# A change to a kernel

A Trainium2 kernel in raw Bass. Each change is traced through the code before it is run; then its result is given, and at the end why.

## The inputs

From the reference program:

~~~python
kernel_name = 'mk_flamingo_gated_d1_seqx_r8_b4b61e'
~~~

The reference program's inputs, by name, type and shape:

~~~text
x: float32 [16, 128, 128]
ctx_2048: float32 [16, 128, 256]
mask_BxS2_fk1: float32 [16, 128]
g_xattn: float32 [1]
g_ffn: float32 [1]
L0_xattn_W_src: float32 [256, 256]
L0_xattn_b_src: float32 [256]
L0_xattn_W_tgt: float32 [128, 128]
L0_xattn_b_tgt: float32 [128]
L0_xattn_W_out: float32 [128, 256]
L0_xattn_b_out: float32 [128]
L0_ffn_w1: float32 [8, 352, 128]
L0_ffn_w2: float32 [8, 128, 352]
L0_ffn_w3: float32 [8, 352, 128]
L0_ffn_new_w1: float32 [1, 352, 128]
L0_ffn_new_w2: float32 [1, 128, 352]
L0_ffn_new_w3: float32 [1, 352, 128]
L0_ffn_gate_weight: float32 [8, 128]
L0_ffn_new_gate_weight: float32 [1, 128]
L0_ffn_gate_bias: float32 [1]
~~~

## The kernel

This version passes the check below. Parts that the changes do not touch are left out, as marked.

~~~python
from contextlib import ExitStack
import concourse.bass as bass
from concourse import mybir
ALU = mybir.AluOpType
ACT = mybir.ActivationFunctionType
AX = mybir.AxisListType
F32 = mybir.dt.float32
BF16 = mybir.dt.bfloat16
I32 = mybir.dt.int32
P = 128
NB = 16
D = 128
FC = 2
H, HD = 8, 16
HP = 32
UN = 4
NG = NB // UN
GT = UN * P
NE, HID = 9, 352
CH = [(0, 128), (128, 128), (256, 96)]
NC = len(CH)
KH_POOL, KH_DVE = 2, 5
NT = 2 * NB + NE - 1
# ... lines 24 to 29 stand in the diff
LN_EPS = 1e-5
TOP_EPS = 1e-20
KNEE = 8.0
# ... lines 33 to 39 stand in the diff
    with ExitStack() as ctx:
        def sb(name, shape, dt=F32):
            return ctx.enter_context(nc.sbuf_tensor(name, shape, dt))
        def ps(name, shape):
            return ctx.enter_context(nc.psum_tensor(name, shape, F32))
        def sem(name):
            return ctx.enter_context(nc.semaphore(name))
        cst = sb("cst", [P, NCONST])
        at, part = 0, {}
# ... lines 49 to 51 left out
        ident, head_rows, low_first = part["ident"], part["head_rows"], part["low_first"]
        gates, tgates = sb("gates", [P, 2]), sb("tgates", [P, 2])
        w_src = sb("w_src", [P, FC, 2 * D])
        w_tgt = sb("w_tgt", [P, D])
        w_out, w_outg = sb("w_out", [P, 2, D]), sb("w_outg", [P, 2, D])
        b_key, b_qry = sb("b_key", [P, 1]), sb("b_qry", [P, 1])
# ... lines 58 to 66 stand in the diff
        xs = sb("xs", [P, NB, D])
# ... lines 68 to 74 stand in the diff
        vals = sb("vals", [P, NB, D])
        q_cur = sb("q_cur", [P, UN, P])
        v_cur = sb("v_cur", [P, UN, H, HP])
        mx = sb("mx", [P, 2, H])
        shifted, probs = sb("shifted", [P, 2, H, P]), sb("probs", [P, 2, H, P])
        probsT = sb("probsT", [P, 2, H, P])
# ... lines 81 to 103 stand in the diff
        yt = flat[1][:, 2 * NC * P:2 * NC * P + TR * D].rearrange("p (r d) -> p r d", r=TR)
        n13, n2 = NE * 2 * HID, NE * NC * D
# ... lines 106 to 110 left out
        ps_a, ps_b = ps("ps_a", [P, GT]), ps("ps_b", [P, GT])
        bank = [score_ps[:, i // 2, UN * (i % 2):UN * (i % 2) + UN, :] for i in range(4)]
        bank += [pt_ps[:, 0, :, :], pt_ps[:, 1, :, :]]
        bank = [b.rearrange("p a t -> p (a t)") for b in bank] + [ps_a[:, :], ps_b[:, :]]
# ... lines 115 to 121 stand in the diff
        st_out = sem("st_out")
        dve_chain, act_chain, pool_set = sem("dve_chain"), sem("act_chain"), sem("pool_set")
        scaled_w = sem("scaled_w")
        stats1, var1, rstd1, ln1 = sem("stats1"), sem("var1"), sem("rstd1"), sem("ln1")
        xn1_turned, xn1_copied = sem("xn1_turned"), sem("xn1_copied")
        v_mm, k_mm, q_mm, r_mm = sem("v_mm"), sem("k_mm"), sem("q_mm"), sem("r_mm")
        v_done, k_done, q_done, r_done = sem("v_done"), sem("k_done"), sem("q_done"), sem("r_done")
        kh_pool, kh_dve, kh_act, res_done, bias_set = sem("kh_pool"), sem("kh_dve"), sem("kh_act"), sem("res_done"), sem("bias_set")
        cur_set, scores, maxed, shift, prob = sem("cur_set"), sem("scores"), sem("maxed"), sem("shift"), sem("prob")
        pt_a, pt_b, pt_copied, pv, o_copied = sem("pt_a"), sem("pt_b"), sem("pt_copied"), sem("pv"), sem("o_copied")
# ... lines 132 to 155 stand in the diff
            return not isinstance(b, int) or b >= n
        def tile_turns(eng, step):
            for k in range(TR):
# ... lines 159 to 167 left out
        def _(sp):
            sp.dma_start(xs[:, 0:UN, :], x[0:UN].rearrange("b t d -> t b d")).then_inc(ld_x[0], 16)
            sp.dma_start(cst[:], consts).then_inc(ld_first, 16)
            sp.dma_start(w_src[:], w_srcT).then_inc(ld_first, 16)
            sp.dma_start(w_tgt[:], w_tgtT).then_inc(ld_first, 16)
            with sp.Fori(0, NG // 2) as i:
                for r in range(2):
# ... lines 175 to 191 stand in the diff
            for g in range(NG):
                for c in range(2):
                    sp.dma_start(ys[:, c, g * UN:(g + 1) * UN, :], y_tok[:, c, g * UN:(g + 1) * UN, :]).then_inc(ld_y[g], 16)
# ... lines 195 to 199 left out
        def _(act):
# ... lines 201 to 218 left out
            with act.Fori(0, NG // 2) as i:
                for r in range(2):
# ... lines 221 to 223 left out
                    nc.scalar.copy(xn1T[:, r, :], ps_a[:, :]).then_inc(xn1_copied, 1)
                    act.wait_ge(k_done, j + 2)
                    for h in range(KH_DVE, H):
# ... lines 227 to 233 stand in the diff
                        act.wait_ge(pv, b - 1)
                    act.wait_ge(pt_a, b + 1)
                    nc.scalar.copy(probsT[:, q, 0:UN, :], pt_ps[:, 0, :, :]).then_inc(pt_copied, 1)
                    act.wait_ge(pt_b, b + 1)
                    nc.scalar.copy(probsT[:, q, UN:H, :], pt_ps[:, 1, :, :]).then_inc(pt_copied, 1)
# ... lines 239 to 245 stand in the diff
                    if after(b, 2):
                        act.wait_ge(o_mm, b - 1)
                    nc.scalar.copy(updT[:, r % 2, :], ps_b[:, 0:P]).then_inc(u_copied, 1)
                if on(k, 1):
                    b = k - 1
                    act.wait_ge(pv, b + 1)
                    if after(b, 2):
                        act.wait_ge(o_turned, b - 1)
                    nc.scalar.copy(oT[:, (r - 1) % 2, :, :], ps_a[:, 0:2 * P].rearrange("p (a t) -> p a t", a=2)).then_inc(o_copied, 1)
                if on(k, 0):
                    act.wait_ge(shift, k + 1)
# ... lines 257 to 274 stand in the diff
                if has(k, 1):
# ... lines 276 to 286 left out
                if has(k, 0):
# ... lines 288 to 290 left out
                    nc.scalar.copy(xgT[:, r % 2, :], bank[6][:, 0:P]).then_inc(x_copied, 1)
            tile_turns(act, tile)
        @block.gpsimd
# ... lines 294 to 308 stand in the diff
                nc.gpsimd.tensor_tensor(rs1[:, here], ve1[:, here], minus_half[:], ALU.pow).then_inc(rstd1, 1)
            with pool.Fori(0, NG // 2) as i:
                for r in range(2):
                    j = i * 2 + r
                    pool.wait_ge(k_done, j + 2)
                    for h in range(KH_POOL):
                        last = nc.gpsimd.tensor_tensor(kheads[:, h, bass.ds(j * GT, GT)], kT[:, r, :],
                                                       head_rows[:, h:h + 1].to_broadcast([P, GT]), ALU.mult)
                    last.then_inc(kh_pool, 1)
# ... lines 318 to 324 stand in the diff
                    nc.gpsimd.tensor_copy(q_cur[:, r, :], qT[:, bass.ds(k * P, P)])
# ... lines 326 to 355 stand in the diff
                        pool.wait_ge(ids_copied, NT)
                    pool.indirect_dma_start(y_rows[:, :], bass.IndirectOffsetOnAxis(ap=ids[:, place:place + 1], axis=0), yt[:, place, :], None,
                                            bounds_check=last_row, oob_is_err=False).then_inc(st_y[place], 16)
            tile_turns(pool, tile)
        @block.vector
        def _(dve):
            links = [0]
            def link(ins):
                links[0] += 1
# ... lines 365 to 373 stand in the diff
                    nc.vector.bn_stats(st1[:, b, :], xs[:, b, :]).then_inc(stats1, 1)
                dve.wait_ge(stats1, (j + 1) * UN)
                for b in range(j * UN, (j + 1) * UN):
                    last = nc.vector.bn_aggr(mv1[:, b, :], st1[:, b, :])
# ... lines 378 to 380 left out
            with dve.Fori(0, NG // 2) as i:
                for r in range(2):
# ... lines 383 to 401 left out
                    for h in range(KH_POOL, KH_DVE):
                        last = nc.vector.tensor_scalar(kheads[:, h, bass.ds(j * GT, GT)], kT[:, r, :], head_rows[:, h:h + 1], None, ALU.mult)
                    last.then_inc(kh_dve, 1)
                    dve.wait_ge(q_mm, j + 1)
                    nc.vector.scalar_tensor_tensor(qT[:, cols], bank[2], b_qry[:, 0:1], mask_b[:, cols], ALU.add, ALU.mult).then_inc(q_done, 1)
                    dve.wait_ge(r_mm, j + 3)
# ... lines 408 to 415 stand in the diff
                    turned = ps_b[:, 0:2 * P].rearrange("p (h c) -> p h c", h=H)
                    nc.vector.reciprocal(rden[:, q, :], turned[:, :, HD]).then_inc(rdened, 1)
                    dve.wait_ge(rdened, b + 1)
                    if after(b, 2):
                        dve.wait_ge(u_turned, b - 1)
                    nc.vector.tensor_tensor(upd[:, q, :].rearrange("p (h d) -> p h d", h=H), turned[:, :, 0:HD],
                                            rden[:, q, :].unsqueeze(2).to_broadcast([P, H, HD]), ALU.mult).then_inc(normed, 1)
# ... lines 423 to 431 stand in the diff
                    dve.wait_ge(scores, k + 1)
                    nc.vector.tensor_reduce(mx[:, q, :], score_ps[:, q, :, :], AX.X, ALU.max).then_inc(maxed, 1)
                    dve.wait_ge(maxed, k + 1)
                    if after(k, 2):
# ... lines 436 to 441 stand in the diff
                    dve.wait_ge(o_mm, b + 1)
                    if after(b, 2):
                        dve.wait_ge(ln2, b - 1)
                    nc.vector.tensor_tensor(x2[:, q, :], ps_b[:, 2 * P:3 * P], here, ALU.add).then_inc(x2_done, 1)
                    dve.wait_ge(x2_done, b * 3 + 1)
                    nc.vector.bn_stats(st2[:, q, :], x2[:, q, :]).then_inc(x2_done, 1)
                    dve.wait_ge(x2_done, b * 3 + 2)
                    nc.vector.tensor_scalar(here, x2[:, q, :], 1.0, None, ALU.mult).then_inc(x2_kept, 1)
# ... lines 450 to 512 stand in the diff
                if has(k, 2):
# ... lines 514 to 526 left out
                if has(k, 2):
                    t, place = k - 2, (r - 2) % TR
                    turn = i if r >= 2 else i - 1
# ... lines 530 to 535 stand in the diff
                here = slice(g * UN, (g + 1) * UN)
# ... lines 537 to 541 left out
        def _(pe):
            pe.wait_ge(ld_first, 3 * 16)
            pe.wait_ge(scaled_w, 1)
            with pe.Fori(0, NG // 2) as i:
                for r in range(2):
# ... lines 547 to 560 left out
                    for b in range(UN):
                        last = nc.tensor.transpose(ps_a[:, b * P:(b + 1) * P], xn1[:, r, b, :], ident)
# ... lines 563 to 565 left out
                    nc.tensor.matmul(bank[2], w_tgt[:], xn1T[:, r, :], start=True, stop=True).then_inc(q_mm, 1)
                    pe.wait_ge(r_done, j + 1)
# ... lines 568 to 574 stand in the diff
                    if after(k, 2):
                        pe.wait_ge(shift, k - 1)
                    for half in range(2):
                        dst = score_ps[:, q, half * UN:(half + 1) * UN, :]
                        nc.tensor.matmul(dst, q_cur[:, r, :], kheads[:, half * UN:(half + 1) * UN, bass.ds(k * P, P)], start=True, stop=False)
                        last = nc.tensor.matmul(dst, share[:], bias_b[:, bass.ds(k * P, P)].unsqueeze(1).to_broadcast([P, UN, P]),
# ... lines 581 to 590 left out
                if on(k, 1):
                    b, q = k - 1, (r - 1) % 2
                    pe.wait_ge(prob, b + 1)
                    for half, done in enumerate((pt_a, pt_b)):
                        if after(b, 1):
                            pe.wait_ge(pt_copied, b * 2 - 1 + half)
                        for h in range(UN):
                            last = nc.tensor.transpose(pt_ps[:, half, h, :], probs[:, q, half * UN + h, :], ident)
                        last.then_inc(done, 1)
                if on(k, 3):
                    b, q = k - 3, (r - 3) % 2
                    pe.wait_ge(ln2, b + 1)
# ... lines 603 to 609 stand in the diff
                    nc.tensor.transpose(ps_b[:, 0:P], upd[:, q, :], ident).then_inc(u_turned, 1)
                if on(k, 1):
                    b, q, place = k - 1, (r - 1) % 2, (r - 1) % UN
                    if after(b, 2):
                        pe.wait_ge(l_copied, b - 1)
                    for h in range(H):
                        pe.wait_ge(pt_copied, b * 2 + 1 + h // UN) if h % UN == 0 else None
                        row = HP * (h % UN)
                        last = nc.tensor.matmul(ps_a[row:row + HP, (h // UN) * P:(h // UN + 1) * P], v_cur[:, place, h, :], probsT[:, q, h, :],
# ... lines 619 to 649 stand in the diff
            loaded, carried = {}, pe.alloc_register("carried")
            def expert(t, at):
                if at not in loaded:
# ... lines 653 to 700 left out
def kernel(x, ctx_2048, mask_BxS2_fk1, g_xattn, g_ffn, L0_xattn_W_src, L0_xattn_b_src, L0_xattn_W_tgt, L0_xattn_b_tgt,
# ... lines 702 to 713 left out
    parts = {
        "ident": np.eye(P),
        "head_rows": np.arange(P)[:, None] // HD == np.arange(H),
        "low_first": np.arange(NE, 0, -1),
# ... lines 718 to 723 stand in the diff
    arrays = {
        "x": x,
        "ctxT": split(np.asarray(ctx_2048).reshape(NB * P, FC * P).T),
# ... lines 727 to 739 left out
        "gate_b": np.concatenate([np.zeros(NE - 1, np.float32), L0_ffn_gate_bias]),
    }
    arrays = {"in_" + k: np.ascontiguousarray(v) for k, v in arrays.items()}
# ... lines 743 to 749 stand in the diff
    return r.results[0]["out_0"]
~~~

## The check

Each version is built for the chip and then run in the instruction-level simulator with its race detector on. The run must end, and the outputs must be finite and agree with the reference within bounds. A version can fail by a data race, a semaphore race, a deadlock, NaN or inf, wrong values, a read of memory that it has not written, or a refusal by the build. The simulator fills memory that was never written with NaN and refuses most reads of bytes that still belong to an earlier tile.

## Change 1, to the kernel above

~~~diff
--- before.py
+++ after.py
@@ -24,6 +24,7 @@
 TR = 8
 RW = D + 2
 C_ID, C_WEIGHT = D, D + 1
+CAP = NB * P + P
 NOWHERE = 1 << 20
 SCALE = HD ** -0.5
 MASKED = -1.0e30
@@ -33,7 +34,8 @@
 FLOOR = -88.72
 STRETCH = 1024.0
 TAKEN = -1.0e6
-CONSTS = {"ident": P, "head_rows": H, "low_first": NE, "tile_first": NB, "experts_below": NE * NE, "tiles": NT, "rows_below": P}
+CONSTS = {"ident": P, "head_rows": H, "low_first": NE, "tile_first": NB, "experts_below": NE * NE, "tiles": NT, "rows_below": P,
+          "first_rows": NE, "first_ids": 2 * UN, "nowhere": 1}
 NCONST = sum(CONSTS.values())
 def build(nc, x, ctxT, mask, maskT, g2, consts, w_srcT, b_src, w_tgtT, b_tgt, w_outT, b_out,
           w13T, w2T, gateT, gate_b, x_rows, y_rows, out):
@@ -58,9 +60,7 @@
         b_val = sb("b_val", [P, D])
         b_res, b_resg = sb("b_res", [P, D]), sb("b_resg", [P, D])
         mask_t, live_t = sb("mask_t", [P, NB]), sb("live_t", [P, NB])
-        stage = sb("stage", [P, 2, NB, RW])
-        room = stage[:].rearrange("p c b w -> p (c b w)")
-        mask_b = room[:, 0:NB * P]
+        mask_b = sb("mask_b", [P, NB * P])
         bias_b = sb("bias_b", [P, NB * P], BF16)
         share = sb("share", [P, P], BF16)
         minus_half = sb("minus_half", [P, UN])
@@ -68,7 +68,7 @@
         st1, mv1 = sb("st1", [P, NB, 6]), sb("mv1", [P, NB, 2])
         ve1, rs1 = sb("ve1", [P, NB]), sb("rs1", [P, NB])
         xn1, xn1T = sb("xn1", [P, 2, UN, D]), sb("xn1T", [P, 2, GT])
-        ctx_r = room[:, NB * P:NB * P + 2 * FC * GT].rearrange("p (r f t) -> p r f t", r=2, f=FC)
+        ctx_r = sb("ctx_r", [P, 2, FC, GT])
         kT = sb("kT", [P, 2, GT])
         qT = sb("qT", [P, NB * P])
         kheads = sb("kheads", [P, H, NB * P])
@@ -81,23 +81,30 @@
         oT = sb("oT", [P, 2, 2, P])
         rden, upd, updT = sb("rden", [P, 2, H]), sb("upd", [P, 2, D]), sb("updT", [P, 2, P])
         st2, mv2, ve2, rs2 = sb("st2", [P, 2, 6]), sb("mv2", [P, 2, 2]), sb("ve2", [P, 2]), sb("rs2", [P, 2])
-        x2, xn2 = sb("x2", [P, 2, D]), sb("xn2", [P, 2, D])
-        xn2T = sb("xn2T", [P, NB * P])
+        x2, xn2 = sb("x2", [P, 2, D]), sb("xn2", [P, UN, D])
+        xn2T = sb("xn2T", [P, 2, P])
         gate_w, gate_bb = sb("gate_w", [P, NE]), sb("gate_bb", [P, NE])
-        lgT = qT[0:NE, :]
-        z, sig, key, pick = (sb(n, [P, NB, NE]) for n in ("z", "sig", "key", "pick"))
-        one, two, cw = (sb(n, [P, NB, NE]) for n in ("one", "two", "cw"))
-        both = sb("both", [P, NB, NE], BF16)
-        high = sb("high", [P, NB * NE + 1])
-        best, first, total = (sb(n, [P, NB]) for n in ("best", "first", "total"))
+        GZ = UN * NE
+        logits, sigs = sb("logits", [P, 2 * GZ + 1]), sb("sigs", [P, 2 * GZ + 1])
+        key, pick = sb("key", [P, UN, NE]), sb("pick", [P, UN, NE])
+        choices, chosen_of = sb("choices", [P, 2, UN, NE]), sb("chosen_of", [P, 2, UN, NE])
+        both = sb("both", [P, UN, NE], BF16)
+        best, first, total, sel_sig = sb("best", [P, UN]), sb("first", [P, UN]), sb("total", [P, UN]), sb("sel_sig", [P, 2, UN])
+        ranks = sb("ranks", [P, GZ + NE])
         rows_below, ones = sb("rows_below", [P, P], BF16), sb("ones", [P, P], BF16)
-        filled, below = sb("filled", [P, NE, NB]), sb("below", [P, NE, NE])
-        tiles_of, start, end, first_row = (sb(n, [P, NE]) for n in ("tiles_of", "start", "end", "first_row"))
-        slot_f, slot = sb("slot_f", [P, 2, NB]), sb("slot", [P, 2, NB], I32)
+        next_row = sb("next_row", [P, NE])
+        label, slot_f, slot = sb("label", [P, 2, UN, 2]), sb("slot_f", [P, 2, UN]), sb("slot", [P, 2, UN], I32)
+        stage = sb("stage", [P, 2, UN, RW])
+        pad_at = sb("pad_at", [1, NE], I32)
+        count, filled, below = sb("count", [1, NE]), sb("filled", [1, NE, NB]), sb("below", [1, NE, NE])
+        tiles_of, start, end, skip = (sb(n, [1, NE]) for n in ("tiles_of", "start", "end", "skip"))
+        skipped, row_f, row_of = sb("skipped", [1, NT, NE]), sb("row_f", [1, NT]), sb("row_of", [1, NT], I32)
+        ranked_row = sb("ranked_row", [P, UN, NE])
         passed, expert_f = sb("passed", [1, NT, NE]), sb("expert_f", [1, NT])
         expert_of = sb("expert_of", [1, NT], I32)
         pad_row = sb("pad_row", [P, RW])
-        xg, xgT, ids, no_id = sb("xg", [P, TR, RW]), sb("xgT", [P, 2, P]), sb("ids", [P, TR], I32), sb("no_id", [P, 1], I32)
+        ids_in = sb("ids_in", [P, TR], I32)
+        xg, xgT, ids, zero = sb("xg", [P, TR, RW]), sb("xgT", [P, 2, P]), sb("ids", [P, TR], I32), sb("zero", [P, 1], I32)
         flat = [t[:].rearrange("p a h t -> p (a h t)") for t in (shifted, probs)] + [kheads[:].rearrange("p h t -> p (h t)")]
         gated, hid = (flat[0][:, i * 2 * HID:(i + 1) * 2 * HID].rearrange("p (r h) -> p r h", r=2) for i in range(2))
         hidT = flat[1][:, 0:2 * NC * P].rearrange("p (r c t) -> p r c t", r=2, c=NC)
@@ -115,7 +122,8 @@
         ld_first, ld_out, ld_mask, ld_gate = (sem(n) for n in ("ld_first", "ld_out", "ld_mask", "ld_gate"))
         ld_x = [sem(f"ld_x{n}") for n in range(NG)]
         ld_ctx = [sem(f"ld_ctx{n}") for n in range(2)]
-        ld_w13, ld_w2, st_pad, st_rows = sem("ld_w13"), sem("ld_w2"), sem("st_pad"), sem("st_rows")
+        ld_w13, ld_w2, st_pad = sem("ld_w13"), sem("ld_w2"), sem("st_pad")
+        st_rows = [sem(f"st_rows{n}") for n in range(UN)]
         ld_tile = [sem(f"ld_tile{n}") for n in range(TR)]
         st_y = [sem(f"st_y{n}") for n in range(TR)]
         ld_y = [sem(f"ld_y{n}") for n in range(NG)]
@@ -132,24 +140,27 @@
         o_turned, rdened, normed, u_turned, u_copied = (sem(n) for n in ("o_turned", "rdened", "normed", "u_turned", "u_copied"))
         o_mm, x2_done, x2_kept, var2, rstd2, ln2, l_turned, l_copied = (sem(n) for n in (
             "o_mm", "x2_done", "x2_kept", "var2", "rstd2", "ln2", "l_turned", "l_copied"))
-        lg_mm, lg_copied, lg_turned, lg_biased, sig_exp = (sem(n) for n in (
-            "lg_mm", "lg_copied", "lg_turned", "lg_biased", "sig_exp"))
+        lg_mm, lg_kept, lg_ready, sig_exp, route_chain = (sem(n) for n in (
+            "lg_mm", "lg_kept", "lg_ready", "sig_exp", "route_chain"))
         ids_copied = sem("ids_copied")
-        pad_set, staged, ids_set, chosen, ranked, slots_set, table_set = (sem(n) for n in (
-            "pad_set", "staged", "ids_set", "chosen", "ranked", "slots_set", "table_set"))
+        pad_set, staged, chosen, ranked, ranks_kept, label_set, pads_known, rows_known, table_set = (sem(n) for n in (
+            "pad_set", "staged", "chosen", "ranked", "ranks_kept", "label_set", "pads_known", "rows_known", "table_set"))
         x_turned, x_copied, h1_mm, h3_mm, silu_done, hid_done = (sem(n) for n in (
             "x_turned", "x_copied", "h1_mm", "h3_mm", "silu_done", "hid_done"))
         ha_turned, hb_turned, ha_copied, hb_copied, y_mm, y_done, y_added = (sem(n) for n in (
             "ha_turned", "hb_turned", "ha_copied", "hb_copied", "y_mm", "y_done", "y_added"))
         block = ctx.enter_context(nc.Block())
         def turns(eng, step):
-            for k in range(UN):
-                step(k, k)
-            with eng.Fori(1, NG) as g:
+            for k in range(2 * UN):
+                step(k, k % UN, k // UN)
+            with eng.Fori(2, NG) as i:
                 for r in range(UN):
-                    step(g * UN + r, r)
-            for k in range(NB, NB + 3):
-                step(k, k % UN)
+                    step(i * UN + r, r, i)
+            for k in range(NB, NB + 8):
+                step(k, k % UN, k // UN)
+        def routed(k, i, lag):
+            group = i - lag
+            return group if not isinstance(k, int) or 0 <= group < NG else None
         def on(k, lag):
             return not isinstance(k, int) or 0 <= k - lag < NB
         def after(b, n):
@@ -175,17 +186,26 @@
                     sp.wait_ge(r_mm, i * 2 + r + 1)
                     sp.dma_start(ctx_r[:, r, :, :], ctxT[:, :, bass.ds((i * 2 + r) * GT, GT)]).then_inc(ld_ctx[r], 16)
             sp.wait_ge(pad_set, 2)
-            sp.dma_start(x_rows.rearrange("(n p) w -> p n w", p=P), pad_row[:].unsqueeze(1).to_broadcast([P, NT, RW])).then_inc(st_pad, 16)
+            sp.dma_start(x_rows[NE * CAP:NE * CAP + P], pad_row[:]).then_inc(st_pad, 16)
             sp.wait_ge(scores, NB)
             sp.dma_start(w13, w13T.rearrange("e p a b -> p e a b")).then_inc(ld_w13, 16)
             sp.dma_start(w2, w2T.rearrange("e p a b -> p e a b")).then_inc(ld_w2, 16)
-            sp.wait_ge(st_rows, 2 * NB * 16)
+            sp.wait_ge(pads_known, 1)
+            for e in range(NE):
+                at = sp.value_load(pad_at[0:1, e:e + 1], min_val=e * CAP, max_val=e * CAP + NB * P)
+                sp.dma_start(x_rows[bass.ds(at, P), :], pad_row[:]).then_inc(st_pad, 16)
+            sp.wait_ge(rows_known, 1)
+            sp.wait_ge(st_pad, (NE + 1) * 16)
+            for p in range(UN):
+                sp.wait_ge(st_rows[p], NG * 32 + 1)
             for r in range(TR):
-                sp.dma_start(xg[:, r, :], x_rows[r * P:(r + 1) * P]).then_inc(ld_tile[r], 16)
+                row = sp.value_load(row_of[0:1, r:r + 1], min_val=0, max_val=NE * CAP)
+                sp.dma_start(xg[:, r, :], x_rows[bass.ds(row, P), :]).then_inc(ld_tile[r], 16)
             with sp.Fori(1, NT // TR) as i:
                 for r in range(TR):
                     sp.wait_ge(st_y[r], i * 16)
-                    sp.dma_start(xg[:, r, :], x_rows[bass.ds((i * TR + r) * P, P)]).then_inc(ld_tile[r], 16)
+                    row = sp.value_load(row_of[0:1, bass.ds(i * TR + r, 1)], min_val=0, max_val=NE * CAP)
+                    sp.dma_start(xg[:, r, :], x_rows[bass.ds(row, P), :]).then_inc(ld_tile[r], 16)
             for r in range(TR):
                 sp.wait_ge(st_y[r], (NT // TR) * 16)
             y_tok = y_rows.rearrange("(c b t) d -> t c b d", c=2, t=P)
@@ -227,7 +247,7 @@
                         last = nc.scalar.activation(kheads[:, h, bass.ds(j * GT, GT)], kT[:, r, :], ACT.Copy,
                                                     scale=head_rows[:, h:h + 1])
                     last.then_inc(kh_act, 1)
-            def step(k, r):
+            def step(k, r, i):
                 if on(k, 1):
                     b, q = k - 1, (r - 1) % 2
                     if after(b, 2):
@@ -239,7 +259,9 @@
                 if on(k, 3):
                     b = k - 3
                     act.wait_ge(l_turned, b + 1)
-                    nc.scalar.copy(xn2T[:, bass.ds(b * P, P)], ps_a[:, 0:P]).then_inc(l_copied, 1)
+                    if after(b, 2):
+                        act.wait_ge(lg_mm, b - 1)
+                    nc.scalar.copy(xn2T[:, (r - 3) % 2, :], ps_a[:, 0:P]).then_inc(l_copied, 1)
                 if on(k, 2):
                     b = k - 2
                     act.wait_ge(u_turned, b + 1)
@@ -257,18 +279,19 @@
                     if after(k, 2):
                         act.wait_ge(pt_b, k - 1)
                     nc.scalar.activation(probs[:, r % 2, :, :], shifted[:, r % 2, :, :], ACT.Exp, scale=SCALE).then_inc(prob, 1)
-                if on(k, 3):
-                    b = k - 3
+                if r == 2 and routed(k, i, 1) is not None:
+                    g = routed(k, i, 1)
+                    act.wait_ge(lg_ready, g + 1)
+                    if not isinstance(g, int) or g >= 1:
+                        act.wait_ge(label_set, g * UN - 2)
+                    nc.scalar.activation(sigs[:], logits[:], ACT.Exp, scale=-1.0).then_inc(sig_exp, 1)
+                if on(k, 6):
+                    b, place = k - 6, (r - 6) % UN
                     act.wait_ge(ln2, b + 1)
-                    nc.scalar.copy(stage[:, :, bass.ds(b, 1), 0:D].rearrange("p c o d -> p (c o) d"),
-                                   xn2[:, (r - 3) % 2, :].unsqueeze(1).to_broadcast([P, 2, D])).then_inc(staged, 1)
+                    g = i - 2 if r < 2 else i - 1
+                    act.wait_ge(st_rows[place], g * 32 + 1)
+                    nc.scalar.copy(stage[:, :, place, 0:D], xn2[:, place, :].unsqueeze(1).to_broadcast([P, 2, D])).then_inc(staged, 1)
             turns(act, step)
-            for g in range(NG):
-                act.wait_ge(lg_mm, g + 1)
-                nc.scalar.copy(lgT[:, g * GT:(g + 1) * GT], bank[g][0:NE, :]).then_inc(lg_copied, 1)
-            act.wait_ge(lg_biased, 2)
-            nc.scalar.activation(sig[:], z[:], ACT.Exp, scale=-1.0).then_inc(sig_exp, 1)
-            nc.scalar.activation(high[:], high[:], ACT.Exp, scale=-1.0).then_inc(sig_exp, 1)
             nc.scalar.preload_act_table(ACT.Silu)
             act.wait_ge(table_set, 1)
             def tile(k, r, i):
@@ -294,15 +317,15 @@
         def _(pool):
             nc.gpsimd.memset(minus_half[:], -0.5)
             nc.gpsimd.memset(share[:], 1.0 / P)
-            nc.gpsimd.memset(no_id[:], 0)
+            nc.gpsimd.memset(zero[:], 0)
             nc.gpsimd.memset(ones[:], 1.0)
             nc.gpsimd.memset(pad_row[:], 0.0).then_inc(pad_set, 1)
             pool.wait_ge(pad_set, 1)
-            nc.gpsimd.iota(pad_row[:, C_ID:C_ID + 1].bitcast(I32), pattern=[[0, 1]], base=NOWHERE, channel_multiplier=1).then_inc(pad_set, 1)
             nc.gpsimd.memset(v_cur[:], 0.0).then_inc(pool_set, 1)
             pool.wait_ge(pool_set, 1)
             pool.wait_ge(ld_first, 3 * 16)
             pool.wait_ge(scaled_w, 2)
+            nc.gpsimd.tensor_copy(pad_row[:, C_ID:C_ID + 1], part["nowhere"]).then_inc(pad_set, 1)
             for j in range(NG):
                 here = slice(j * UN, (j + 1) * UN)
                 pool.wait_ge(var1, j + 1)
@@ -318,7 +341,7 @@
                     pool.wait_ge(r_done, j + 2)
                     here = xs[:, bass.ds(j * UN, UN), :]
                     nc.gpsimd.tensor_tensor(here, here, b_resg[:].unsqueeze(1).to_broadcast([P, UN, D]), ALU.add).then_inc(res_done, 1)
-            def step(k, r):
+            def step(k, r, i):
                 if on(k, 0):
                     if after(k, UN):
                         pool.wait_ge(pv, k - UN + 1)
@@ -326,30 +349,30 @@
                     nc.gpsimd.tensor_tensor(v_cur[:, r, :, 0:HD], vals[:, bass.ds(k, 1), :].rearrange("p o (h d) -> p (o h) d", h=H),
                                             mask_t[:, bass.ds(k, 1)].unsqueeze(1).to_broadcast([P, H, HD]), ALU.mult)
                     nc.gpsimd.tensor_copy(v_cur[:, r, :, HD:HD + 1], live_t[:, bass.ds(k, 1)].unsqueeze(1).to_broadcast([P, H, 1])).then_inc(cur_set, 1)
+                g = routed(k, i, 2) if r >= 1 else None
+                places = {1: (0,), 2: (1,), 3: (2, 3)}[r] if g is not None else ()
+                if places:
+                    pool.wait_ge(label_set, g * UN + places[-1] + 2)
                 if on(k, 3):
                     b, q = k - 3, (r - 3) % 2
                     pool.wait_ge(var2, b + 1)
                     nc.gpsimd.tensor_tensor(rs2[:, q:q + 1], ve2[:, q:q + 1], minus_half[:, 0:1], ALU.pow).then_inc(rstd2, 1)
+                for p in places:
+                    for c in range(2):
+                        pool.indirect_dma_start(x_rows[:, :], bass.IndirectOffsetOnAxis(ap=slot[:, c, p:p + 1], axis=0), stage[:, c, p, :], None,
+                                                bounds_check=last_slot, oob_is_err=False).then_inc(st_rows[p], 16)
             pool.wait_ge(v_done, NG + 1)
             pool.wait_ge(q_done, NG + 1)
             pool.wait_ge(bias_set, 2)
+            last_slot = pool.to_reg(NE * CAP - 1)
             turns(pool, step)
-            pool.wait_ge(staged, NB)
-            nc.gpsimd.iota(stage[:, :, :, C_ID:C_ID + 1].bitcast(I32).rearrange("p c b o -> p (c b o)"), pattern=[[P, 2 * NB]], base=0, channel_multiplier=1).then_inc(ids_set, 1)
-            pool.wait_ge(ids_set, 1)
-            pool.wait_ge(st_pad, 16)
-            pool.wait_ge(slots_set, 2)
-            for c in range(2):
-                for b in range(NB):
-                    pool.indirect_dma_start(x_rows[:, :], bass.IndirectOffsetOnAxis(ap=slot[:, c, b:b + 1], axis=0), stage[:, c, b, :], None,
-                                            bounds_check=NT * P - 1, oob_is_err=False).then_inc(st_rows, 16)
             last_row = pool.to_reg(2 * NB * P - 1)
             def tile(k, r, i):
                 if has(k, 0):
                     if has(k, 1):
                         pool.wait_ge(ids_copied, k)
                     pool.wait_ge(y_done, k + 1)
-                    nc.gpsimd.tensor_tensor(ids[:, r:r + 1], xg[:, r, C_ID:C_ID + 1].bitcast(I32), no_id[:], ALU.add).then_inc(ids_copied, 1)
+                    nc.gpsimd.tensor_tensor(ids[:, r:r + 1], ids_in[:, r:r + 1], zero[:], ALU.add).then_inc(ids_copied, 1)
                 if has(k, 1):
                     place = (r - 1) % TR
                     if isinstance(k, int) and k == NT:
@@ -365,9 +388,9 @@
                 ins.then_inc(dve_chain, 1)
                 dve.wait_ge(dve_chain, links[0])
             for s, places in ((v_done, 1), (k_done, 1), (q_done, 1), (r_done, 1), (xn1_copied, 1), (kh_pool, 2), (kh_act, 2),
-                              ):
+                              (label_set, 1), *((s, 1) for s in st_rows)):
                 dve.sem_inc(s, places)
-            nc.vector.memset(high[:, NB * NE:NB * NE + 1], KNEE).then_inc(r_mm, 2)
+            nc.vector.memset(logits[:, 2 * GZ:2 * GZ + 1], KNEE).then_inc(r_mm, 2)
             for j in range(NG):
                 dve.wait_ge(ld_x[j], 16)
                 for b in range(j * UN, (j + 1) * UN):
@@ -408,8 +431,72 @@
                     nc.vector.tensor_tensor(xs[:, here, :], bank[3].rearrange("p (b d) -> p b d", b=UN), xs[:, here, :], ALU.add).then_inc(r_done, 1)
             nc.vector.tensor_scalar(bias_b[:], mask_b[:], 0.0, MASKED, ALU.is_equal, ALU.mult).then_inc(bias_set, 1)
             nc.vector.tensor_copy(rows_below[:], part["rows_below"])
+            nc.vector.tensor_copy(next_row[:], part["first_rows"])
+            nc.vector.tensor_copy(label[:, :, :, 0], part["first_ids"].rearrange("p (c b) -> p c b", c=2))
             nc.vector.tensor_scalar(live_t[:], mask_t[:], 0.0, None, ALU.not_equal).then_inc(bias_set, 1)
-            def step(k, r):
+            route_links = {}
+            LINKS = {"clamp": 1, "choose": 15, "place": 9}
+            def route_link(g, stage_name, ins):
+                route_links[stage_name] = route_links.get(stage_name, 0) + 1
+                before = sum(n for name, n in LINKS.items() if list(LINKS).index(name) < list(LINKS).index(stage_name))
+                ins.then_inc(route_chain, 1)
+                dve.wait_ge(route_chain, g * sum(LINKS.values()) + before + route_links[stage_name])
+            high = logits[:, GZ:2 * GZ].rearrange("p (b e) -> p b e", b=UN)
+            high_sig = sigs[:, GZ:2 * GZ].rearrange("p (b e) -> p b e", b=UN)
+            def wide(v):
+                return v[:].unsqueeze(2).to_broadcast([P, UN, NE])
+            def clamp(g):
+                route_links.clear()
+                dve.wait_ge(lg_kept, g * UN + UN)
+                z = logits[:, 0:GZ]
+                nc.vector.tensor_scalar(logits[:, GZ:2 * GZ], z, KNEE, None, ALU.max).then_inc(lg_ready, 1)
+                route_link(g, "clamp", nc.vector.tensor_scalar(key[:].rearrange("p b e -> p (b e)"), z, FLOOR, KNEE, ALU.max, ALU.min))
+                assert route_links["clamp"] == LINKS["clamp"]
+            def choose(g):
+                route_links.clear()
+                def then(ins):
+                    route_link(g, "choose", ins)
+                dve.wait_ge(sig_exp, g + 1)
+                then(nc.vector.tensor_scalar(sigs[:], sigs[:], 1.0, None, ALU.add))
+                then(nc.vector.reciprocal(sigs[:], sigs[:]))
+                then(nc.vector.tensor_scalar(high_sig, high_sig, sigs[:, 2 * GZ:2 * GZ + 1], STRETCH, ALU.subtract, ALU.mult))
+                then(nc.vector.tensor_tensor(key[:], key[:], high_sig, ALU.add))
+                for c in range(2):
+                    then(nc.vector.tensor_reduce(best[:], key[:], AX.X, ALU.max))
+                    then(nc.vector.tensor_tensor(pick[:], key[:], wide(best), ALU.is_equal))
+                    then(nc.vector.tensor_tensor(pick[:], pick[:], low_first.unsqueeze(1).to_broadcast([P, UN, NE]), ALU.mult))
+                    then(nc.vector.tensor_reduce(first[:], pick[:], AX.X, ALU.max))
+                    then(nc.vector.tensor_tensor(choices[:, c, :, :], pick[:], wide(first), ALU.is_equal))
+                    if c == 0:
+                        then(nc.vector.scalar_tensor_tensor(key[:], choices[:, c, :, :], TAKEN, key[:], ALU.mult, ALU.add))
+                assert route_links["choose"] == LINKS["choose"]
+                if not isinstance(g, int) or g >= 1:
+                    dve.wait_ge(ranked, g)
+                nc.vector.tensor_tensor(both[:], choices[:, 0, :, :], choices[:, 1, :, :], ALU.add).then_inc(chosen, 1)
+            def place_rows(g):
+                route_links.clear()
+                def then(ins):
+                    route_link(g, "place", ins)
+                def of_choices(v):
+                    return v.unsqueeze(1).to_broadcast([P, 2, GZ])
+                flat_choices, flat_of = (t[:].rearrange("p c b e -> p c (b e)") for t in (choices, chosen_of))
+                dve.wait_ge(chosen, g + 1)
+                dve.wait_ge(ranks_kept, g + 1)
+                dve.wait_ge(label_set, g * UN + 1)
+                then(nc.vector.tensor_tensor(flat_of, flat_choices, of_choices(sigs[:, 0:GZ]), ALU.mult))
+                then(nc.vector.tensor_reduce(sel_sig[:], chosen_of[:], AX.X, ALU.add))
+                then(nc.vector.tensor_tensor(total[:], sel_sig[:, 0, :], sel_sig[:, 1, :], ALU.add))
+                then(nc.vector.tensor_scalar(total[:], total[:], TOP_EPS, None, ALU.add))
+                then(nc.vector.reciprocal(total[:], total[:]))
+                then(nc.vector.tensor_scalar(total[:], total[:], tgates[:, 1:2], None, ALU.mult))
+                nc.vector.tensor_tensor(label[:, :, :, 1], sel_sig[:], total[:].unsqueeze(1).to_broadcast([P, 2, UN]), ALU.mult)
+                nc.vector.tensor_scalar(label[:, :, :, 0], label[:, :, :, 0], float(GT), None, ALU.add)
+                then(nc.vector.tensor_tensor(ranked_row[:], ranks[:, 0:GZ].rearrange("p (b e) -> p b e", b=UN), next_row[:].unsqueeze(1).to_broadcast([P, UN, NE]), ALU.add))
+                nc.vector.tensor_tensor(next_row[:], next_row[:], ranks[:, GZ:GZ + NE], ALU.add)
+                then(nc.vector.tensor_tensor(flat_of, flat_choices, of_choices(ranked_row[:].rearrange("p b e -> p (b e)")), ALU.mult))
+                then(nc.vector.tensor_reduce(slot_f[:], chosen_of[:], AX.X, ALU.add))
+                assert route_links["place"] == LINKS["place"]
+            def step(k, r, i):
                 if on(k, 2):
                     b, q = k - 2, r % 2
                     dve.wait_ge(o_turned, b + 1)
@@ -423,9 +510,9 @@
                 if on(k, 3):
                     b, q = k - 3, (r - 3) % 2
                     dve.wait_ge(rstd2, b + 1)
-                    if after(b, 2):
-                        dve.wait_ge(staged, b - 1)
-                    nc.vector.tensor_scalar(xn2[:, q, :], x2[:, q, :], mv2[:, q, 0:1], rs2[:, q:q + 1],
+                    if after(b, UN):
+                        dve.wait_ge(staged, b - UN + 1)
+                    nc.vector.tensor_scalar(xn2[:, (r - 3) % UN, :], x2[:, q, :], mv2[:, q, 0:1], rs2[:, q:q + 1],
                                             ALU.subtract, ALU.mult).then_inc(ln2, 1)
                 if on(k, 0):
                     q = r % 2
@@ -436,6 +523,18 @@
                         dve.wait_ge(prob, k - 1)
                     nc.vector.tensor_tensor(shifted[:, q, :, :], score_ps[:, q, :, :], mx[:, q, :].unsqueeze(2).to_broadcast([P, H, P]),
                                             ALU.subtract).then_inc(shift, 1)
+                if r == 3 and routed(k, i, 1) is not None:
+                    choose(routed(k, i, 1))
+                if r == 0 and routed(k, i, 2) is not None:
+                    place_rows(routed(k, i, 2))
+                if on(k, 3):
+                    b, place = k - 3, (r - 3) % UN
+                    dve.wait_ge(lg_mm, b + 1)
+                    nc.vector.tensor_tensor(logits[:, place * NE:(place + 1) * NE], ps_b[:, 3 * P:3 * P + NE], gate_bb[:], ALU.add).then_inc(lg_kept, 1)
+                if r == 3 and routed(k, i, 1) is not None:
+                    g = routed(k, i, 1)
+                    dve.wait_ge(ranked, g + 1)
+                    nc.vector.tensor_copy(ranks[:], ps_b[:, 3 * P + NE:3 * P + NE + GZ + NE]).then_inc(ranks_kept, 1)
                 if on(k, 2):
                     b, q = k - 2, r % 2
                     here = xs[:, bass.ds(b, 1), :].rearrange("p o d -> p (o d)")
@@ -450,63 +549,33 @@
                     nc.vector.bn_aggr(mv2[:, q, :], st2[:, q, :]).then_inc(x2_done, 1)
                     dve.wait_ge(x2_done, b * 3 + 3)
                     nc.vector.tensor_scalar(ve2[:, q:q + 1], mv2[:, q, 1:2], LN_EPS, None, ALU.add).then_inc(var2, 1)
+                if r == 2 and routed(k, i, 1) is not None:
+                    clamp(routed(k, i, 1))
+                g = routed(k, i, 2) if r < 3 else None
+                places = {0: (0,), 1: (1,), 2: (2, 3)}[r] if g is not None else ()
+                for p in places:
+                    dve.wait_ge(staged, g * UN + p + 1)
+                    nc.vector.tensor_copy(stage[:, :, p, C_ID:C_ID + 2], label[:, :, p, :])
+                    nc.vector.tensor_copy(slot[:, :, p], slot_f[:, :, p]).then_inc(label_set, 1)
             dve.wait_ge(res_done, NG)
+            dve.wait_ge(ld_gate, 2 * 16)
             turns(dve, step)
-            dve.wait_ge(x2_kept, NB)
-            dve.wait_ge(ld_gate, 2 * 16)
-            dve.wait_ge(lg_turned, 1)
-            logits = bank[4][:, 0:NB * NE].rearrange("p (b e) -> p b e", b=NB)
-            high3 = high[:, 0:NB * NE].rearrange("p (b e) -> p b e", b=NB)
-            def wide(v):
-                return v[:].unsqueeze(2).to_broadcast([P, NB, NE])
-            nc.vector.tensor_tensor(z[:], logits, gate_bb[:].unsqueeze(1).to_broadcast([P, NB, NE]), ALU.add).then_inc(lg_biased, 1)
-            dve.wait_ge(lg_biased, 1)
-            nc.vector.tensor_scalar(high3, z[:], KNEE, None, ALU.max).then_inc(lg_biased, 1)
-            link(nc.vector.tensor_scalar(key[:], z[:], FLOOR, KNEE, ALU.max, ALU.min))
-            dve.wait_ge(sig_exp, 2)
-            nc.vector.tensor_scalar(sig[:], sig[:], 1.0, None, ALU.add)
-            link(nc.vector.tensor_scalar(high[:], high[:], 1.0, None, ALU.add))
-            nc.vector.reciprocal(sig[:], sig[:])
-            link(nc.vector.reciprocal(high[:], high[:]))
-            link(nc.vector.tensor_scalar(high3, high3, high[:, NB * NE:NB * NE + 1], STRETCH, ALU.subtract, ALU.mult))
-            link(nc.vector.tensor_tensor(key[:], key[:], high3, ALU.add))
-            for choice in (one, two):
-                link(nc.vector.tensor_reduce(best[:], key[:], AX.X, ALU.max))
-                link(nc.vector.tensor_tensor(pick[:], key[:], wide(best), ALU.is_equal))
-                link(nc.vector.tensor_tensor(pick[:], pick[:], low_first.unsqueeze(1).to_broadcast([P, NB, NE]), ALU.mult))
-                link(nc.vector.tensor_reduce(first[:], pick[:], AX.X, ALU.max))
-                link(nc.vector.tensor_tensor(choice[:], pick[:], wide(first), ALU.is_equal))
-                if choice is one:
-                    link(nc.vector.scalar_tensor_tensor(key[:], one[:], TAKEN, key[:], ALU.mult, ALU.add))
-            nc.vector.tensor_tensor(both[:], one[:], two[:], ALU.add).then_inc(chosen, 1)
-            dve.wait_ge(chosen, 1)
-            link(nc.vector.tensor_tensor(cw[:], both[:], sig[:], ALU.mult))
-            link(nc.vector.tensor_reduce(total[:], cw[:], AX.X, ALU.add))
-            link(nc.vector.tensor_scalar(total[:], total[:], TOP_EPS, None, ALU.add))
-            link(nc.vector.reciprocal(total[:], total[:]))
-            link(nc.vector.tensor_scalar(total[:], total[:], tgates[:, 1:2], None, ALU.mult))
-            link(nc.vector.tensor_tensor(cw[:], cw[:], wide(total), ALU.mult))
-            dve.wait_ge(staged, NB)
-            for c, choice in enumerate((one, two)):
-                link(nc.vector.tensor_tensor(pick[:], choice[:], cw[:], ALU.mult))
-                link(nc.vector.tensor_reduce(stage[:, c, :, C_WEIGHT], pick[:], AX.X, ALU.add))
-            dve.wait_ge(ranked, 2)
-            rank = bank[5][:, 0:NB * NE].rearrange("p (b e) -> p b e", b=NB)
-            link(nc.vector.tensor_tensor(filled[:], bank[6][:, 0:NE].unsqueeze(2).to_broadcast([P, NE, NB]),
-                                         part["tile_first"].unsqueeze(1).to_broadcast([P, NE, NB]), ALU.is_gt))
+            nc.vector.tensor_copy(pad_at[:], next_row[0:1]).then_inc(pads_known, 1)
+            link(nc.vector.tensor_tensor(count[:], next_row[0:1], part["first_rows"][0:1], ALU.subtract))
+            link(nc.vector.tensor_tensor(filled[:], count[:].unsqueeze(2).to_broadcast([1, NE, NB]),
+                                         part["tile_first"][0:1].unsqueeze(1).to_broadcast([1, NE, NB]), ALU.is_gt))
             link(nc.vector.tensor_reduce(tiles_of[:], filled[:], AX.X, ALU.add))
-            link(nc.vector.tensor_tensor(below[:], part["experts_below"].rearrange("p (e f) -> p e f", e=NE),
-                                         tiles_of[:].unsqueeze(1).to_broadcast([P, NE, NE]), ALU.mult))
+            nc.vector.tensor_scalar(skip[:], tiles_of[:], -float(P), float(CAP), ALU.mult, ALU.add)
+            link(nc.vector.tensor_tensor(below[:], part["experts_below"][0:1].rearrange("p (e f) -> p e f", e=NE),
+                                         tiles_of[:].unsqueeze(1).to_broadcast([1, NE, NE]), ALU.mult))
             link(nc.vector.tensor_reduce(start[:], below[:], AX.X, ALU.add))
-            nc.vector.tensor_tensor(end[:], start[:], tiles_of[:], ALU.add)
-            link(nc.vector.tensor_scalar(first_row[:], start[:], float(P), None, ALU.mult))
-            link(nc.vector.tensor_tensor(key[:], rank, first_row[:].unsqueeze(1).to_broadcast([P, NB, NE]), ALU.add))
-            for c, choice in enumerate((one, two)):
-                link(nc.vector.tensor_tensor(pick[:], choice[:], key[:], ALU.mult))
-                link(nc.vector.tensor_reduce(slot_f[:, c, :], pick[:], AX.X, ALU.add))
-                nc.vector.tensor_copy(slot[:, c, :], slot_f[:, c, :]).then_inc(slots_set, 1)
+            link(nc.vector.tensor_tensor(end[:], start[:], tiles_of[:], ALU.add))
             link(nc.vector.tensor_tensor(passed[:], part["tiles"][0:1].unsqueeze(2).to_broadcast([1, NT, NE]),
-                                         end[0:1].unsqueeze(1).to_broadcast([1, NT, NE]), ALU.is_ge))
+                                         end[:].unsqueeze(1).to_broadcast([1, NT, NE]), ALU.is_ge))
+            link(nc.vector.tensor_tensor(skipped[:], passed[:], skip[:].unsqueeze(1).to_broadcast([1, NT, NE]), ALU.mult))
+            link(nc.vector.tensor_reduce(row_f[:], skipped[:], AX.X, ALU.add))
+            link(nc.vector.scalar_tensor_tensor(row_f[:], part["tiles"][0:1], float(P), row_f[:], ALU.mult, ALU.add))
+            nc.vector.tensor_scalar(row_of[:], row_f[:], float(NE * CAP), None, ALU.min).then_inc(rows_known, 1)
             link(nc.vector.tensor_reduce(expert_f[:], passed[:], AX.X, ALU.add))
             nc.vector.tensor_scalar(expert_of[:], expert_f[:], NE - 1.0, None, ALU.min).then_inc(table_set, 1)
             def tile(k, r, i):
@@ -530,6 +599,7 @@
                     dve.wait_ge(y_mm, t + 1)
                     if not isinstance(k, int) or t >= TR:
                         dve.wait_ge(st_y[place], turn * 16)
+                    nc.vector.tensor_copy(ids_in[:, place:place + 1], xg[:, place, C_ID:C_ID + 1])
                     nc.vector.tensor_scalar(yt[:, place, :], bank[7][:, 0:D], xg[:, place, C_WEIGHT:C_WEIGHT + 1], None, ALU.mult).then_inc(y_done, 1)
             tile_turns(dve, tile)
             for g in range(NG):
@@ -568,7 +638,7 @@
                     for b in range(UN):
                         last = nc.tensor.matmul(bank[3][:, b * P:(b + 1) * P], xn1T[:, r, b * P:(b + 1) * P], w_outg[:, 0, :], start=True, stop=True)
                     last.then_inc(r_mm, 1)
-            def step(k, r):
+            def step(k, r, i):
                 if on(k, 0):
                     q = r % 2
                     pe.wait_ge(cur_set, k + 1)
@@ -603,7 +673,7 @@
                     if isinstance(b, int) and b == NB - 1:
                         pass
                     pe.wait_ge(o_copied, b + 2) if on(k, 2) else None
-                    nc.tensor.transpose(ps_a[:, 0:P], xn2[:, q, :], ident).then_inc(l_turned, 1)
+                    nc.tensor.transpose(ps_a[:, 0:P], xn2[:, (r - 3) % UN, :], ident).then_inc(l_turned, 1)
                 if on(k, 2):
                     b, q = k - 2, r % 2
                     pe.wait_ge(normed, b + 1)
@@ -619,31 +689,31 @@
                                                 start=True, stop=True, tile_position=(0, row))
                     last.then_inc(pv, 1)
                 if on(k, 2):
+                    pe.wait_ge(u_copied, k - 1)
+                if on(k, 3):
+                    b, q = k - 3, (r - 3) % 2
+                    pe.wait_ge(l_copied, b + 1)
+                    if isinstance(k, int) and k > NB:
+                        pe.wait_ge(x2_done, min(k - 2, NB) * 3 - 2)
+                    nc.tensor.matmul(ps_b[:, 3 * P:3 * P + NE], xn2T[:, q, :], gate_w[:], start=True, stop=True).then_inc(lg_mm, 1)
+                if r == 3 and routed(k, i, 1) is not None:
+                    pe.wait_ge(chosen, routed(k, i, 1) + 1)
+                    sel, at = both[:].rearrange("p b e -> p (b e)"), 3 * P + NE
+                    nc.tensor.matmul(ps_b[:, at:at + GZ], rows_below[:], sel, start=True, stop=False, skip_group_check=True)
+                    for n in range(1, UN):
+                        nc.tensor.matmul(ps_b[:, at + n * NE:at + GZ], ones[:], sel[:, 0:(UN - n) * NE], start=False, stop=(n == UN - 1), skip_group_check=True)
+                    for b in range(UN):
+                        last = nc.tensor.matmul(ps_b[:, at + GZ:at + GZ + NE], ones[:], both[:, b, :], start=(b == 0), stop=(b == UN - 1), skip_group_check=True)
+                    last.then_inc(ranked, 1)
+                if on(k, 2):
                     b, q = k - 2, r % 2
-                    pe.wait_ge(u_copied, b + 1)
                     nc.tensor.matmul(ps_b[:, 2 * P:3 * P], updT[:, q, :], w_outg[:, 1, :], start=True, stop=True).then_inc(o_mm, 1)
             pe.wait_ge(kh_pool, NG + 2)
             pe.wait_ge(kh_dve, NG)
             pe.wait_ge(kh_act, NG + 2)
             pe.wait_ge(bias_set, 2)
+            pe.wait_ge(ld_gate, 2 * 16)
             turns(pe, step)
-            pe.wait_ge(ld_gate, 2 * 16)
-            pe.wait_ge(l_copied, NB)
-            for g in range(NG):
-                nc.tensor.matmul(bank[g][0:NE, :], gate_w[:], xn2T[:, g * GT:(g + 1) * GT], start=True, stop=True).then_inc(lg_mm, 1)
-            pe.wait_ge(lg_copied, NG)
-            for b in range(NB):
-                last = nc.tensor.transpose(bank[4][:, b * NE:(b + 1) * NE], lgT[:, b * P:(b + 1) * P], ident[0:NE, 0:NE])
-            last.then_inc(lg_turned, 1)
-            pe.wait_ge(chosen, 1)
-            sel = both[:].rearrange("p b e -> p (b e)")
-            nc.tensor.matmul(bank[5][:, 0:NB * NE], rows_below[:], sel, start=True, stop=False, skip_group_check=True)
-            for n in range(1, NB):
-                last = nc.tensor.matmul(bank[5][:, n * NE:NB * NE], ones[:], sel[:, 0:(NB - n) * NE], start=False, stop=(n == NB - 1), skip_group_check=True)
-            last.then_inc(ranked, 1)
-            for b in range(NB):
-                last = nc.tensor.matmul(bank[6][:, 0:NE], ones[:], both[:, b, :], start=(b == 0), stop=(b == NB - 1))
-            last.then_inc(ranked, 1)
             pe.wait_ge(table_set, 1)
             pe.wait_ge(ld_w13, 16)
             pe.wait_ge(ld_w2, 16)
@@ -718,6 +788,9 @@
         "tile_first": np.arange(NB) * P,
         "experts_below": (np.arange(NE)[None, :] < np.arange(NE)[:, None]).reshape(-1),
         "tiles": np.arange(NT),
+        "first_rows": np.arange(NE) * CAP,
+        "first_ids": (np.arange(2)[:, None] * NB * P + np.arange(UN) * P).reshape(1, -1) + np.arange(P)[:, None] - GT,
+        "nowhere": NOWHERE + np.arange(P)[:, None],
         "rows_below": np.arange(P)[:, None] < np.arange(P)[None, :],
     }
     consts = np.concatenate([np.broadcast_to(parts[n], (P, w)) for n, w in CONSTS.items()], axis=1).astype(np.float32)
@@ -743,7 +816,7 @@
     nc = bacc.Bacc("TRN2", target_bir_lowering=False, num_devices=1)
     args = [nc.dram_tensor(k, v.shape, mybir.dt.from_np(v.dtype), kind="ExternalInput").ap() for k, v in arrays.items()]
     out = nc.dram_tensor("out_0", (NB, P, D), F32, kind="ExternalOutput").ap()
-    x_rows = nc.dram_tensor("x_rows", (NT * P, RW), F32).ap()
+    x_rows = nc.dram_tensor("x_rows", (NE * CAP + P, RW), F32).ap()
     y_rows = nc.dram_tensor("y_rows", (2 * NB * P, D), F32).ap()
     build(nc, *args, x_rows, y_rows, out)
     r = run_bass_kernel_spmd(nc, [arrays], core_ids=[0])
~~~

### Trace

1. Hunks in order.
 - `CAP` = 2176; new constants `first_rows`, `first_ids`, `nowhere`.
 - `mask_b` and `ctx_r` leave `stage`. `xn2` gets 4 slots, `xn2T` 2. Routing buffers become per group of 4 blocks.
 - `st_rows` becomes 4 semaphores. New ones are `lg_kept`, `lg_ready`, `route_chain`, `ranks_kept`, `label_set`, `pads_known` and `rows_known`.
 - `turns` peels 8 steps, loops i = 2..3, and drains k = 16..23.
 - SP writes one spare pad block, nine dynamic pad blocks, then loads tiles by `row_of`.
 - ScalarE: `xn2T` ring, `sigs` at r=2, `stage` at lag 6.
 - GpSimd: float pad ids, scatter inside `step`.
 - VectorE: `clamp`, `choose`, `place_rows`, logits and ranks read from `ps_b`, table arithmetic on one partition, `ids_in`.
 - TensorE: gate matmul and rank matmuls into `ps_b` columns 384..437, ahead of `o_mm`.
 - Host: three constants, `x_rows` of NE*CAP+P rows.

2. Does each group run once? For k=4..7, i=1, lag 1 gives group 0. The loop gives lag 1 groups 1 and 2, lag 2 groups 0 and 1. At i=4, lag 1 is 3 and lag 2 is 2; at i=5, lag 1 is absent and lag 2 is 3. All four groups run, and lag 6 ends at k=21.

3. Do the chain counts match? `choose` has 4 links, then 5, 1 and 5, totalling 15. `place_rows` has six, then `ranked_row`, `flat_of` and `slot_f`, totalling 9. With the clamp that is 25 per group. `place_rows(0)` at k=8 precedes `clamp(1)` at k=10, so the bases 0 and 25 agree.

4. Staging. `label_set` starts at 1 and rises 4 per group. GpSimd waits for `g*UN + places[-1] + 2`: 2 for place 0, 3 for place 1, 5 for places 2 and 3, matching. `stage` reuse at k=10 is block 4, place 0, g=1: `st_rows[0] >= 33` is both group 0 scatters in full. VectorE rewrites `slot` only after `staged`, which follows that wait. `xn2` block 4 waits for `staged >= 1`, block 0 copied. These places are ordered.

5. Sigmoids. `clamp(0)` ends VectorE step 6, after block 3's logits. ScalarE takes `lg_ready >= 1` in step 6; VectorE's `choose` needs `sig_exp` in step 7. For g=1 ScalarE waits for `label_set >= 2`, raised after `place_rows(0)` read `sigs`. In step 6, ScalarE's copies feeding `lg_mm` and `o_mm` precede its `lg_ready` wait, so no cycle forms there.

6. Could step 7 deadlock? TensorE signals `lg_mm`, waits for `chosen`, signals `ranked`, then `o_mm`. VectorE does `choose`, reads the logits, waits for `ranked`, and then waits for `o_mm`. The two orders are compatible.

7. Rows. For tile t inside expert e, `row_f` is t*128 plus the sum over earlier experts of 2176 − 128*tiles, that is e*2176 + (t−start)*128. Past the last tile, `ALU.min` gives 19584, the spare pad block. The nine pads begin at the first unused row and cover the ragged tail; at a count of 2048 a pad ends exactly at (e+1)*CAP. SP waits for `(NE + 1) * 16` and for all `st_rows` at 129 before loading. The pad writes and scatters name disjoint rows, by address.

8. Ids. `first_ids` starts at minus 512 and each group adds 512, giving c*2048 + b*128 + p. Pads hold 2^20+p, exact in fp32, and the output scatter drops them. `ids_in` precedes `y_done` on VectorE, and its reuse follows `st_y[place]`.

9. Rank matmuls. Columns 393..428 are opened by `start=True`, and the shifted products add to written columns. Columns 429..437 form a later group, so clearing bits harms no open sum. Every operand fits one bank: 438 of 512 columns.

10. Is `ps_b` guarded as a bank? It is [128, 512] fp32, exactly 2 KiB. The Trainium skill's PSUM page says two engines on one bank and quadrant at once collide even on disjoint columns, so the guard must cover the bank. Before the gate matmul, `pe.wait_ge(u_copied, k - 1)` closes ScalarE's read of columns 0..127. `ln2 >= b+1`, awaited in the same step, depends on block k−3's `x2`, so that VectorE read of columns 256..383 is over too.

11. What closes the new logits read? At k=4, TensorE writes columns 384..392 and signals `lg_mm` = 2. VectorE then runs `dve.wait_ge(lg_mm, b + 1)` and reads `ps_b[:, 3 * P:3 * P + NE]`, signalling `lg_kept`. TensorE's next printed instruction is `nc.tensor.matmul(ps_b[:, 2 * P:3 * P], updT...)`, with no wait between. The only consumer of `lg_kept` is `clamp` on VectorE. The `o_mm` write and the logits read are unordered from k=3 onward.

12. Could an older wait order that pair? VectorE waits for `o_mm` only after the logits read, which says nothing about TensorE starting late. `u_copied` was already satisfied ahead of the gate matmul. `chosen` at r=3 is raised before that step's logits read. None does.

13. At r=3 a second case appears: k=7 signals `ranked`, VectorE copies columns 393..437 of `ps_b`, and TensorE goes straight to `o_mm` in the same bank. `ranks_kept` is awaited only by VectorE in `place_rows`. The rank matmuls likewise follow `lg_mm` without `lg_kept`, while block 4's logits may be being read.

14. Weighing. Counts, rows, ids and ring reuse hold up; no cycle or unwritten read was found. Byte ranges in `ps_b` are disjoint, so values could still come out right where only bytes are compared. By bank, the matmul write beside VectorE's read has no ordering, and it is met first in the early steps of `turns`. Lines 581 to 590 are left out, but they stand before the gate matmul and cannot order what follows it. The forecast is a PSUM bank conflict on `ps_b`, with the remaining doubt being whether disjoint columns are reported.

Verdict before the run: it fails with a data race (chance of passing: 36 in 100).

### Result

The version failed with a data race.

~~~text
PsumBankConflict: PSUM bank conflict (core 0): DVE READ(ps_b) and the earlier PE WRITE(ps_b) both use PSUM bank 7, partitions 0-31, and nothing orders them: the earlier instruction is PE instruction #150 and engine DVE is only synchronized with PE instructions through #149.
Prior Instruction I-2878 :  PE Matmult out=[dt.float32@ps_b_set+256:[[512, 128], [1, 128]]] in=[dt.float32@w_outg_set+128:[[256, 128], [1, 128]], dt.float32@updT_set+128:[[256, 128], [1, 128]]] start_tensor_calc=True stop_tensor_calc=True tile_size=(128, 128) tile_position=(0, 0)  update:S[o_mm]++1
Current Instruction I-1813 : DVE TensorTensor wait:S[lg_mm]>=1 out=[dt.float32@logits_set:[[73, 128], [1, 9]]] in=[dt.float32@ps_b_set+384:[[512, 128], [1, 9]], dt.float32@gate_bb_set:[[9, 128], [1, 9]]] op=AluOpType.add  update:S[lg_kept]++1
~~~

## Trying a fix

Steps 11 and 13 found it: the DVE read waiting for `lg_mm` >= 1 is block 0's logits read at k=3; PE #150, I-2878, is block 1's `o_mm` matmul. TensorE must await `lg_kept` before further `ps_b` writes, and likewise `ranks_kept` after the rank matmuls.

~~~diff
--- before.py
+++ after.py
@@ -697,4 +697,5 @@
                         pe.wait_ge(x2_done, min(k - 2, NB) * 3 - 2)
                     nc.tensor.matmul(ps_b[:, 3 * P:3 * P + NE], xn2T[:, q, :], gate_w[:], start=True, stop=True).then_inc(lg_mm, 1)
+                    pe.wait_ge(lg_kept, b + 1)
                 if r == 3 and routed(k, i, 1) is not None:
                     pe.wait_ge(chosen, routed(k, i, 1) + 1)
@@ -706,4 +707,5 @@
                         last = nc.tensor.matmul(ps_b[:, at + GZ:at + GZ + NE], ones[:], both[:, b, :], start=(b == 0), stop=(b == UN - 1), skip_group_check=True)
                     last.then_inc(ranked, 1)
+                    pe.wait_ge(ranks_kept, routed(k, i, 1) + 1)
                 if on(k, 2):
                     b, q = k - 2, r % 2
~~~

Both VectorE reads now end before TensorE writes `ps_b` again. At r=3 VectorE raises `chosen`, reads logits, reads ranks and only then waits for `o_mm`, so neither new wait closes a cycle. Counts fit: 16 for `lg_kept` by k=18, 4 for `ranks_kept` at k=19. The remaining risk is a second fault hidden behind this early stop, in the dynamic row DMAs or in the left-out waits. Chance of passing: 77 in 100.

The patched version stopped with an error in the simulator.

~~~text
RuntimeError: Attempt to update semaphore #113 st_rows0 in software dma but it must start at 0 and instead its value is 1
~~~

### A second try, on top of the first

The bank conflict is gone, so the first cause held; a fault that it hid now shows. GpSimd's scatters raise `st_rows[p]` as software DMAs, whose semaphore must start at 0. The change's `*((s, 1) for s in st_rows)` makes VectorE raise each of the four by 1, so `st_rows0` stands at 1 at the first scatter. The repair drops that increment and takes 1 off both waits: SP's `NG * 32 + 1` and ScalarE's `g * 32 + 1`. At g=0 nothing was scattered, so ScalarE needs no wait. In the loop, however, i=2 with r=0 or 1 gives g=0 in a register, where a Python test cannot skip it. Peeling 12 steps instead of 8 leaves i=3, whose smallest g is 1. The other counts biased in that list are compute semaphores.

~~~diff
--- before.py
+++ after.py
@@ -152,7 +152,7 @@
         block = ctx.enter_context(nc.Block())
         def turns(eng, step):
-            for k in range(2 * UN):
+            for k in range(3 * UN):
                 step(k, k % UN, k // UN)
-            with eng.Fori(2, NG) as i:
+            with eng.Fori(3, NG) as i:
                 for r in range(UN):
                     step(i * UN + r, r, i)
@@ -198,5 +198,5 @@
             sp.wait_ge(st_pad, (NE + 1) * 16)
             for p in range(UN):
-                sp.wait_ge(st_rows[p], NG * 32 + 1)
+                sp.wait_ge(st_rows[p], NG * 32)
             for r in range(TR):
                 row = sp.value_load(row_of[0:1, r:r + 1], min_val=0, max_val=NE * CAP)
@@ -290,5 +290,6 @@
                     act.wait_ge(ln2, b + 1)
                     g = i - 2 if r < 2 else i - 1
-                    act.wait_ge(st_rows[place], g * 32 + 1)
+                    if not isinstance(g, int) or g >= 1:
+                        act.wait_ge(st_rows[place], g * 32)
                     nc.scalar.copy(stage[:, :, place, 0:D], xn2[:, place, :].unsqueeze(1).to_broadcast([P, 2, D])).then_inc(staged, 1)
             turns(act, step)
@@ -389,5 +390,5 @@
                 dve.wait_ge(dve_chain, links[0])
             for s, places in ((v_done, 1), (k_done, 1), (q_done, 1), (r_done, 1), (xn1_copied, 1), (kh_pool, 2), (kh_act, 2),
-                              (label_set, 1), *((s, 1) for s in st_rows)):
+                              (label_set, 1)):
                 dve.sem_inc(s, places)
             nc.vector.memset(logits[:, 2 * GZ:2 * GZ + 1], KNEE).then_inc(r_mm, 2)
~~~

Each `st_rows` semaphore now starts at 0 and ends at 128, four groups of two scatters, which SP awaits. Reuse of a `stage` place at group g still waits for all 32*g. Steps 0 to 11, then 12 to 15, then 16 to 23 each run once, with the same lags. The risks are a loop of a single pass and the parts not yet reached: dynamic pads, scatters and tile loads. Chance of passing: 73 in 100.

The patched version passed the check.

The patched version passed, on the simulator and not on a chip: bank order and semaphore start hold there. Both are cures. The first try's "TensorE must await `lg_kept`" is too strong: any order between the two engines' accesses would do. What is given up is TensorE running on past the two reads, and the loop of `turns`, which now makes one pass. Whether the peeling was needed was not tested: a wait for 0 would have been satisfied at once.

## Why change 1 failed

The deciding rule is on the Trainium skill's PSUM page: a bank and quadrant may be used by one engine at a time, disjoint columns included. The `o_mm` matmul also stands in the kernel before the change. There the gate matmuls came after `turns`, and VectorE's own `x2` read of `ps_b` waited for `o_mm`.

A chip can be harmed too, when the two accesses overlap in time: the page measured `PSUM_COLLISION`, with mostly wrong data for colliding reads.

The second fault has its own rule, on the skill's DMA page and in the message: a software DMA's semaphore must be 0 at its first DMA use. Before the change `st_rows` was one semaphore that only the scatters raised.

The trace in hindsight. Steps 10 to 12 decided it, naming the exact pair, the missing wait and k=3 as the first trip. The result settles step 14's doubt: disjoint columns of one bank are reported.

Step 13's further pairs, the rank copy against `o_mm` and the rank matmuls against the logits read, were real by the code, though the message does not name them. The patched version orders both: TensorE waits for `lg_kept` ahead of the rank matmuls and for `ranks_kept` ahead of `o_mm`.

Step 4 closed `st_rows[0] >= 33` correctly as 1 + 32, but passed over what the seed of 1 does to a DMA semaphore. The first try kept the seed as well, and its run stopped there. The count was right, and the start was not allowed. Step 14's "Counts, rows, ids and ring reuse hold up" is too wide for the same reason.

To carry over. When new matmul outputs move into free columns of a PSUM bank that another accumulation or product already uses, check that every two accesses by different engines to one quadrant of that bank are ordered, not just the matmul and the read of its own columns. When a count is seeded with `sem_inc` to simplify its waits, check first that no software DMA raises that semaphore.
